# A change to a kernel

A Trainium2 kernel in raw Bass. Each change is traced through the code before it is run; then its result is given, and at the end why.

## The inputs

From the reference program:

~~~python
kernel_name = 'mk_hybrid_d1_jaxref_r8_b95f43'
~~~

The reference program's inputs, by name, type and shape:

~~~text
L0_attn_a_x: float32 [16, 256, 128]
L0_attn_a_Wq: float32 [128, 128]
L0_attn_a_Wk: float32 [128, 128]
L0_attn_a_Wv: float32 [128, 128]
L0_attn_a_Wbeta: float32 [64, 128]
L0_attn_a_bbeta: float32 [64]
L0_attn_a_Wmix: float32 [64, 128]
L0_attn_a_bmix: float32 [64]
L0_attn_a_Wout: float32 [128, 128]
L0_attn_a_bout: float32 [128]
L0_attn_a_ln_g: float32 [128]
L0_attn_a_ln_b: float32 [128]
L0_attn_b_Wq: float32 [128, 128]
L0_attn_b_bq: float32 [128]
L0_attn_b_Wk: float32 [128, 8]
L0_attn_b_bk: float32 [8]
L0_attn_b_Wv: float32 [128, 8]
L0_attn_b_bv: float32 [8]
L0_attn_b_Wo: float32 [128, 128]
L0_attn_b_bo: float32 [128]
L0_ffn_Wg: float32 [8, 128, 512]
L0_ffn_Wu: float32 [8, 128, 512]
L0_ffn_Wd: float32 [8, 512, 128]
~~~

## The kernel

This version passes the check below. Parts that the changes do not touch are left out, as marked.

~~~python
from collections import namedtuple
from contextlib import ExitStack
import numpy as np
import concourse.bass as bass
from concourse import mybir
F32 = mybir.dt.float32
F32R = mybir.dt.float32r
BF16 = mybir.dt.bfloat16
ALU = mybir.AluOpType
ACT = mybir.ActivationFunctionType
AX = mybir.AxisListType
P = 128
NSEQ, SEQ, C = 16, 256, 128
TOK = 512
SUB = TOK // P
NT = NSEQ * SEQ // TOK
SPT = TOK // SEQ
HA, DA, MA = 32, 4, 2
HB, DB = 16, 8
NE, FFN = 8, 512
# ... lines 21 to 24 left out
NG, NJ = 4, 4
RG = 32
MASKED = -1e30
UNITS = 12
# ... lines 29 to 34 stand in the diff
    eye = np.eye(P, dtype=np.float32)
    c["ident"] = eye
    pos = np.arange(SEQ, dtype=np.float32)
    inv = (1.0 / 10000.0 ** (np.arange(DA // 2, dtype=np.float32) / (DA // 2))).astype(np.float32)
    d = np.arange(P) // HA
    ang = pos[None, :] * inv[d % (DA // 2)][:, None]
# ... lines 41 to 83 left out
C_B = CPOS["cos_b"][0]
C_MASK = CPOS["mask_rows"][0]
# ... lines 86 to 113 stand in the diff
          ("stack", 1, 1): (15, 1, 2), ("sums", 0, 0): (20, 1, 2), ("sums", 0, 1): (21, 1, 2),
          ("ot", 0): (22, 1, 2), ("out", 0): (23, 1, 2), ("sums", 1, 0): (27, 1, 2), ("sums", 1, 1): (27, 2, 1),
          ("ot", 1): (28, 1, 2), ("out", 1): (29, 1, 2), "fturn": (33, 2, 2)}
# ... lines 117 to 123 left out
def side_cells():
# ... lines 125 to 134 left out
    for s in range(2 * NT):
        put(ffn_slot(s) + BACK_CELL[0], BACK_CELL[1], BACK_CELL[2], ("back", s))
    return found
CELLS, EARLIER, _seen = {}, {}, {}
for (_g, _point, _bank), _key in sorted(side_cells().items(), key=lambda x: x[0]):
    if _key not in CELLS.setdefault((_g, _point), []):
        CELLS[_g, _point].append(_key)
# ... lines 142 to 148 stand in the diff
def after(eng, sem, n):
    if n > 0:
        eng.wait_ge(sem, n)
def program(nc, a_x, a_Wq, a_Wk, a_Wv, a_Wbeta, a_bbeta, a_Wmix, a_bmix, a_Wout, a_bout, a_ln_g, a_ln_b,
            b_Wq, b_bq, b_Wk, b_bk, b_Wv, b_bv, b_Wo, b_bo, f_Wg, f_Wu, f_Wd, consts, out):
    ctx = ExitStack()
    with ctx:
        def sb(name, shape, dt=F32):
            return ctx.enter_context(nc.sbuf_tensor(name, shape, dt))
        def sem(name):
            return ctx.enter_context(nc.semaphore(name))
        def sems(prefix, names):
            return namedtuple(prefix, names)(*[sem(f"{prefix}_{n}") for n in names.split()])
        def spread(ap, n):
            return bass.AP(ap.tensor, ap.offset, [ap.ap[0], [0, n], ap.ap[1]])
        def r3(ap, n):
            return ap.rearrange("p (a b) -> p a b", a=n)
        psum = [ctx.enter_context(nc.psum_tensor(f"bank{i}", [P, 512], F32))[:, :] for i in range(4)]
        pair = ctx.enter_context(nc.psum_tensor("pair", [P, 2, 512], F32))[:, :, :]
        fbank = psum[0:3]
        dbank = psum[3]
        sbank = [pair[:, 0, :], pair[:, 1, :], ctx.enter_context(nc.psum_tensor("single", [P, 512], F32))[:, :]]
        abank = ctx.enter_context(nc.psum_tensor("abank", [P, 512], F32))[:, :]
        X = sb("X", [P, NT, SUB, C])
        CST = sb("CST", [P, C_MASK])
        def cst(name):
            at, w = CPOS[name]
# ... lines 176 to 182 left out
        GB = sb("GB", [P, 4, C])
# ... lines 184 to 186 left out
        BA = sb("BA", [P, 2, MA])
        BMIXD = sb("BMIXD", [P, 2])
        SELR = sb("SELR", [P, 2 * NJ + 4, P], F32R)
        MASKB = sb("MASKB", [P, 3, P], BF16)
        WBH = sb("WBH", [P, 4, P], F32R)
        WBL = sb("WBL", [P, 4, P], F32R)
        WVH = sb("WVH", [P, DB], F32R)
        WVL = sb("WVL", [P, DB], F32R)
        NormT = namedtuple("NormT", "ST MV VE RSTD NM NB")
        def norm_tiles(tag):
# ... lines 197 to 203 stand in the diff
        W = sb("W", [P, WRING, 2, 3, FFN], F32R)
# ... lines 205 to 211 stand in the diff
        kept_w = nc.dram_tensor("kept_w", [NE, P, 2 * 3 * FFN], F32)
        kept_sel = nc.dram_tensor("kept_sel", [P, len(SELS) * P], F32)
        arena = -(-nc.sbuf_base // 64) * 64
        at = {"now": arena}
        def take(name, *shape, dt=F32):
            t = nc.alloc_sbuf_tensor_at(name, [P, *shape], dt, offset=at["now"])
# ... lines 218 to 224 left out
        S = take("S", MA, 5, TOK)
# ... lines 226 to 230 left out
        R1 = take("R1", 2, TOK)
        R2 = take("R2", 2, TOK)
# ... lines 233 to 235 left out
        U = take("U", 2, TOK)
        EX = take("EX", 2, TOK)
        Y = here("Y", u_at, TOK)
        Z = here("Z", u_at + 4 * TOK, SUB, C)
        ZN = here("ZN", u_at + 8 * TOK, SUB, C)
        PQ = take("PQ", TOK)
        TB = take("TB", MA, TOK)
# ... lines 243 to 246 left out
        WS = take("WS", 2, 3, FFN)
# ... lines 248 to 262 left out
        KST = take("KST", TOK, dt=F32R)
# ... lines 264 to 273 left out
        b_end = at["now"]
        assert max(a_end, b_end) <= nc.sbuf_usable_end, (a_end, b_end, nc.sbuf_usable_end)
        ld = sems("ld", "x0 x1 x tables masks sel0 sel wa wb ba bb raw0 raw1")
        pr = sems("prep", "wt wtc la ones wb mask wout ba bmix bqkr bqk zero wh wl wld")
        kept = [sem(f"kept{i}") for i in range(WRING)]
# ... lines 279 to 285 stand in the diff
        F = sems("f", "gate up sil half mul hh hl hlv down ys back done")
        stored = sem("stored")
        def proj_done(t, name):
            return A.proj, len(PROJ) * t + PROJ.index(name) + 1
        def proj_read(t, name):
            if name in ROPED:
                return A.roped, 4 * t + ROPED.index(name) + 1
            if name in GATED:
                return A.gated, 3 * t + GATED.index(name) + 1
            return A.valued, DA * t + int(name[1]) + 1
# ... lines 296 to 304 left out
        def by_sub(ap):
            return ap.rearrange("p (s c) -> p s c", s=SUB)
# ... lines 307 to 326 stand in the diff
            else:
                eng.wait_ge(wfull[x % WRING], 16 * len([y for y in range(NE, x + 1) if y % WRING == x % WRING]))
        def consumed(key):
            if key[0] == "back":
                return F.done, key[1] + 1
# ... lines 332 to 371 left out
        def _(sp):
# ... lines 373 to 404 left out
            for x in range(NE, 2 * NT * NE):
# ... lines 406 to 410 left out
                sp.dma_start(w_slot(x), kept_w[x % NE]).then_inc(wfull[x % WRING], 16)
                if x % NE == 4 and x // NE > NT:
                    t = x // NE - NT - 1
                    sp.wait_ge(F.done, NT + t + 1)
                    sp.dma_start(o_tok[:, t], X[:, t, :, :]).then_inc(stored, 16)
            sp.wait_ge(F.done, 2 * NT)
            sp.dma_start(o_tok[:, NT - 1], X[:, NT - 1, :, :]).then_inc(stored, 16)
            sp.wait_ge(stored, 16 * NT)
        @block.gpsimd
        def _(g):
            def norm_rs(s, t, m):
                g.wait_ge(s.mv, SUB * (m + 1))
                after(g, s.rs, m)
                g.tensor_scalar(t.VE[:, :], t.MV[:, :, 1], LN_EPS, None, ALU.add).then_inc(s.ve, 1)
# ... lines 425 to 428 left out
                g.tensor_tensor(t.NM[:, :], t.MV[:, :, 0], t.RSTD[:, :], ALU.mult).then_inc(s.nm, 1)
                g.wait_ge(s.nm, m + 1)
                g.tensor_scalar(t.NB[:, :], t.NM[:, :], -1.0, None, ALU.mult).then_inc(s.nb, 1)
# ... lines 432 to 438 stand in the diff
                for k in ks:
# ... lines 440 to 490 stand in the diff
                    norm_rs(n_in, TIN, NT + t)
                if r == -12:
                    g.wait_ge(n_in.xn, SUB * (NT + t + 1))
                    if t == 0:
                        g.wait_ge(ld.bb, 48)
                    g.tensor_tensor(X[:, t, :, :], X[:, t, :, :], spread(GB[:, 3, :], SUB), ALU.add).then_inc(B.biased, 1)
                if r in (-6, -5):
# ... lines 498 to 504 left out
                    g.tensor_tensor(QK[:, i, :], B1[:, i, :], B2[:, i, :], ALU.add).then_inc((B.u_q, B.u_k)[i], 1)
# ... lines 506 to 517 stand in the diff
                half = DB // 2
# ... lines 519 to 521 left out
                if slot == first + 1:
                    g.tensor_copy(hd(1)[:, :, 0:half], wq[:, :, half:DB]).then_inc(pr.wb, 1)
                    g.tensor_copy(hd(1)[:, :, half:DB], wq[:, :, 0:half]).then_inc(pr.wb, 1)
                if slot == first + 2:
                    g.tensor_copy(hd(2), spread(WKB[:, :], HB)).then_inc(pr.wb, 1)
                if slot == first + 3:
                    g.tensor_copy(hd(3)[:, :, 0:half], spread(WKB[:, half:DB], HB)).then_inc(pr.wb, 1)
                    g.tensor_copy(hd(3)[:, :, half:DB], spread(WKB[:, 0:half], HB)).then_inc(pr.wb, 1)
# ... lines 530 to 533 left out
                if slot == first + 5:
                    g.wait_ge(pr.wb, 8)
                    g.tensor_tensor(WBL[:, :, :], WB[:, :, :], WBH[:, :, :].bitcast(F32),
                                    ALU.subtract).then_inc(pr.wb, 1)
                    g.tensor_tensor(WVL[:, :], WVB[:, :], WVH[:, :].bitcast(F32), ALU.subtract).then_inc(pr.wb, 1)
                if slot == first + 6:
                    g.wait_ge(ld.masks, 16)
                    for k in range(2):
                        g.tensor_copy(MASKB[:, k, :], MRAW[:, k, :]).then_inc(pr.mask, 1)
                    g.tensor_copy(MASKB[:, 2, :], ident).then_inc(pr.mask, 1)
# ... lines 544 to 547 left out
                if slot == first + 8:
                    br = lambda k: BQKR[:, k, :].rearrange("p (h d) -> p h d", d=DB)
                    bq = BRAW[:, 0:C].rearrange("p (h d) -> p h d", d=DB)
                    g.tensor_copy(BQKR[:, 0, :], BRAW[:, 0:C]).then_inc(pr.bqkr, 1)
                    g.tensor_copy(br(1)[:, :, 0:half], bq[:, :, half:DB]).then_inc(pr.bqkr, 1)
                    g.tensor_copy(br(1)[:, :, half:DB], bq[:, :, 0:half]).then_inc(pr.bqkr, 1)
# ... lines 554 to 560 stand in the diff
                    g.memset(VF[:, :, :], 0.0).then_inc(pr.zero, 1)
            g.memset(ONES[:, :], 1.0).then_inc(pr.ones, 1)
            g.memset(HALF[:, :], -0.5).then_inc(pr.ones, 1)
            g.wait_ge(ld.ba, 80)
# ... lines 565 to 571 stand in the diff
                for t, r in b_tiles(slot):
# ... lines 573 to 575 left out
        def _(act):
            def norm_apply(s, t, m, dst, src):
                act.wait_ge(s.nb, m + 1)
                for k in range(SUB):
                    act.activation(dst[:, k, :], src(k), ACT.Identity, bias=t.NB[:, k:k + 1],
                                   scale=t.RSTD[:, k:k + 1]).then_inc(s.xn, 1)
# ... lines 582 to 599 stand in the diff
                act.activation(XTH[:, s % 2, :], bank, ACT.Copy).then_inc(n_f.hi, 1)
            def in_hi(m, bank):
                act.wait_ge(n_in.tp, m + 1)
                if m < NT:
                    after(act, A.proj, len(PROJ) * m)
                else:
                    act.wait_ge(A.proj, len(PROJ) * NT)
                    after(act, B.v_ready, m - NT)
                act.activation(XH[:, :], bank, ACT.Copy).then_inc(n_in.hi, 1)
            def weights_hi(x):
                act.wait_ge((ld.raw0, ld.raw1)[x % 2], 48 * (x // 2 + 1))
                if x >= WRING:
                    act.wait_ge(F.down, FC * (x - WRING + 1))
# ... lines 613 to 655 stand in the diff
                act.wait_ge(B.t_ready, m + 1)
                if m >= PT_RING // 2:
                    act.wait_ge(B.pv, pv_of(m - PT_RING // 2))
                at = 2 * m % PT_RING
                act.activation(PT[:, at:at + 2, :], pair, ACT.Exp, scale=DB ** -0.5).then_inc(B.t_used, 1)
# ... lines 661 to 669 stand in the diff
                    i = r + 5
                    act.wait_ge((B.u_q, B.u_k)[i], t + 1)
                    after(act, B.kst_ready, t)
                    act.activation(QKH[:, i, :], QK[:, i, :], ACT.Copy).then_inc(B.hi, 1)
                for j, at in enumerate((-3, -2, -2, -1)):
                    if r == at:
                        act.wait_ge(B.st_ready, NJ * t + j + 1)
                        after(act, B.q2_ready, 4 * t)
                        act.activation(QST[:, j, :], sbank[B_CELL[f"qst{j}"][2]], ACT.Copy).then_inc(B.st_used, 1)
                if r == -1:
                    act.wait_ge(B.kst_ready, t + 1)
                    after(act, B.t_ready, 12 * t)
                    act.activation(KST[:, :], sbank[B_CELL["kst"][2]], ACT.Copy).then_inc(B.kst_used, 1)
# ... lines 683 to 707 left out
            for k in range(6):
                w = P if k in (0, 1, 2, 5) else HA * MA
                act.wait_ge(pr.wt, k + 1)
                act.activation(WT[:, k, 0:w], [*psum, *sbank][k][:, 0:w], ACT.Copy).then_inc(pr.wtc, 1)
            act.wait_ge(pr.ba, 1)
            act.activation(BA[:, :, :], abank[:, 0:2 * MA].rearrange("p (a m) -> p a m", a=2), ACT.Copy,
                           scale=0.5).then_inc(pr.ba, 1)
            act.wait_ge(pr.bmix, 2)
            for slot in range(G_FIRST, G_LAST + 1):
# ... lines 717 to 722 left out
                n = unit_of(slot - 1)
                if n is not None:
                    hidden_hi(n)
                for t, r in a_tiles(slot):
# ... lines 727 to 737 stand in the diff
                    act.wait_ge(pr.bqk, 1)
                    act.activation(BQK[:, :], abank[:, 0:4], ACT.Copy).then_inc(pr.bqk, 1)
        @block.tensor
        def _(pe):
            SQ, SL, SK, SKL, SKONE, SID = 0, 1, 2 * NJ, 2 * NJ + 1, 2 * NJ + 2, 2 * NJ + 3
# ... lines 743 to 746 left out
            def gate(n):
# ... lines 748 to 752 left out
                after(pe, F.mul, n - 1)
                w = x % WRING
                split_product(fbank[2 * n % 3], W[:, w, 0, 0, cols], W[:, w, 1, 0, cols], XTH[:, s % 2, :],
                              XTL[:, s % 2, :]).then_inc(F.gate, 1)
# ... lines 757 to 763 stand in the diff
            def down(n):
                s, x, cols = n // UNIT, n // FC, slice(n % FC * P, (n % FC + 1) * P)
                low_done(pe, n)
                if n % UNIT == 0:
                    after(pe, F.ys, s)
                w = x % WRING
                split_product(dbank, W[:, w, 0, 2, cols], W[:, w, 1, 2, cols], HH[:, n % HRING, :],
                              HL[:, n % HRING, :], start=(n % UNIT == 0),
                              stop=(n % UNIT == UNIT - 1)).then_inc(F.down, 1)
            def turn(s, m, dst, src):
                pe.wait_ge(s.xn, SUB * (m + 1))
                for k in range(SUB):
                    x = pe.transpose(dst[:, k * P:(k + 1) * P], src[:, k, :], ident)
                x.then_inc(s.tp, 1)
            def back(s, dst):
                pe.wait_ge(F.ys, s + 1)
# ... lines 780 to 802 left out
            def denominators(t, dst):
                pe.wait_ge(A.prod0, 5 * t + 1)
                pe.wait_ge(A.prod1, 5 * t + 1)
# ... lines 806 to 810 left out
                x.then_inc(A.den, 1)
            def weights(t, m, dst):
                pe.wait_ge(A.wgt, t + 1)
# ... lines 814 to 816 left out
                x.then_inc(A.rep, 1)
            def project_z(t, dst):
                pe.wait_ge(A.y, t + 1)
                for k in range(SUB):
                    cols = slice(k * P, (k + 1) * P)
                    x = pe.matmul(dst[:, cols], Y[:, cols], WOUT[:, :], start=True, stop=True)
# ... lines 823 to 829 stand in the diff
                    denominators(t, dst)
                elif name in ("rep0", "rep1"):
                    weights(t, int(name[3]), dst)
                elif name == "z":
# ... lines 834 to 836 left out
            def rows(t, b, i):
                if (b, i) == (0, 0):
                    pe.wait_ge(B.kst_used, t + 1)
                    pe.wait_ge(B.st_used, NJ * (t + 1))
# ... lines 841 to 843 left out
                ks = [KST[g * RG:(g + 1) * RG, b * SEQ:(b + 1) * SEQ] for g in groups]
# ... lines 845 to 852 left out
                else:
                    half = (units[0] - NG) % 2
# ... lines 855 to 862 left out
            def cols(t, b, i):
                n = SPT * t + b
                z, w = i // 3, i % 3
                q2 = Q2[:, b, 2 * z:2 * z + 2, :]
                if i == 0:
                    pe.wait_ge(B.q2_used, 2 * (n + 1))
                rg = lambda g: slice(g * RG, (g + 1) * RG)
                if w < 2:
# ... lines 871 to 874 left out
                    for x in range(2):
                        m = pe.matmul(r3(pair[:, x, :], 2)[:, :, 0:P], MASKB[:, 2, :], spread(MASKB[:, 1, :], 2),
                                      start=False, stop=True, skip_group_check=True)
                else:
                    key = lambda g: KST[rg(g), b * SEQ + P:(b + 1) * SEQ]
# ... lines 880 to 892 stand in the diff
                if not last:
# ... lines 894 to 905 left out
            def turn_sums(n, a, dst):
                pe.wait_ge(B.os, 2 * (n + 1))
                for j in range(NJ):
                    at = (j % 2) * SEQ + a * P
                    m = pe.transpose(dst[:, j * P:(j + 1) * P], OS[:, j // 2, at:at + P], ident)
                m.then_inc(B.turn, 1)
# ... lines 912 to 933 left out
            def project_b(t, i, dst):
                pe.wait_ge(n_in.lo, NT + t + 1)
                split_product(dst, WBH[:, i, :], WBL[:, i, :], XH[:, :], XL[:, :]).then_inc(B.proj, 1)
# ... lines 937 to 948 left out
            def key_stack(t, bk):
                pe.wait_ge(B.lo, 2 * (t + 1))
                pe.matmul(bk, SELR[:, SK, :], QKH[:, 1, :], start=True, stop=False)
                pe.matmul(bk, SELR[:, SKL, :], QKL[:, 1, :], start=False, stop=False)
# ... lines 953 to 959 stand in the diff
                    project_v(dst)
                elif name == "kst":
                    key_stack(t, dst)
                elif name == "fturn":
                    turn(n_f, NT + t, dst, XNF)
# ... lines 965 to 1040 left out
        def _(v):
            def norm_stats(s, t, m, src):
# ... lines 1043 to 1045 left out
                v.wait_ge(s.st, SUB * (m + 1))
# ... lines 1047 to 1049 left out
            def norm_lo(s, m, src, hi, lo):
                v.wait_ge(s.hi, m + 1)
                v.tensor_tensor(lo, src, hi.bitcast(F32), ALU.subtract).then_inc(s.lo, 1)
            def gated_half(n):
                gated = SG[:, n % 2, :]
                v.wait_ge(F.sil, n + 1)
                v.scalar_tensor_tensor(gated, gated, 1.0, fbank[2 * n % 3], ALU.add, ALU.mult).then_inc(F.half, 1)
# ... lines 1057 to 1073 stand in the diff
                v.tensor_tensor(x, x, by_sub(bank), ALU.add).then_inc(F.done, 1)
            def rope_part(t, k, name, table, dst):
                v.wait_ge(*proj_done(t, name))
                after(v, (A.u_k, A.u_q)[k], t)
                after(v, A.y, t)
# ... lines 1079 to 1099 stand in the diff
                                     ALU.add).then_inc(A.scan, 1)
            def product(t, c):
                v.wait_ge(A.scan, 10 * t + SCANS.index((0, c)) + 1)
                v.wait_ge(A.phi_q, t + 1)
                v.tensor_tensor(S[:, 0, c, :], S[:, 0, c, :], PQ[:, :], ALU.mult).then_inc(A.prod0, 1)
            def weighted(t, m):
                v.wait_ge(A.rs, 2 * t + m + 1)
                v.wait_ge(A.num, 2 * t + m + 1)
# ... lines 1108 to 1175 stand in the diff
                after(v, B.nml, 2 * (n - 1))
                v.wait_ge(B.row_ready, 6 * n + i + 1)
                k = ROW_PAIRS[i][0]
                if k < NG:
                    dst, src = NM[:, b, 0, NJ * k:NJ * (k + 2)], pair.rearrange("p x (j c) -> p (x j) c", j=NJ)
                else:
                    g, half = (k - NG) // 2, (k - NG) % 2
                    dst = r3(NM[:, b, 1, NJ * g:NJ * (g + 2)], 2)[:, :, 2 * half:2 * half + 2]
                    src = pair.rearrange("p x (j c) -> p x j c", j=2)
                v.tensor_reduce(dst, src, AX.X, ALU.max, negate=True).then_inc(B.row_used, 1)
# ... lines 1186 to 1273 left out
            for c in range(DA):
                v.tensor_copy(dh(4 + c), spread(hd(2)[:, c, :], DA)).then_inc(pr.la, 1)
            for m in range(MA):
                hm = WT[:, 3, 0:HA * MA].rearrange("p (h m) -> p m h", m=MA)
                v.tensor_copy(dh(8 + m), spread(hm[:, m, :], DA)).then_inc(pr.la, 1)
            hm = WT[:, 4, 0:HA * MA].rearrange("p (h m) -> p m h", m=MA)
            for b in range(SPT):
                dst = LA[:, 10 + b, :].rearrange("p (b m h) -> p b m h", b=SPT, m=MA)
                for m in range(MA):
                    v.tensor_tensor(dst[:, b, m, :], hm[:, m, :], hm[:, 1 - m, :], ALU.subtract).then_inc(pr.la, 1)
# ... lines 1284 to 1286 left out
            v.tensor_tensor(LAL[:, :, :], LA[:, :, :], LAH[:, :, :].bitcast(F32), ALU.subtract).then_inc(pr.la, 1)
            v.tensor_scalar(WOUT[:, :], WT[:, 5, :], 0.5, None, ALU.mult).then_inc(pr.wout, 1)
            v.wait_ge(pr.ba, 2)
            v.tensor_tensor(BMIXD[:, 0:1], BA[:, 1, 0:1], BA[:, 1, 1:2], ALU.subtract).then_inc(pr.bmix, 1)
            v.wait_ge(pr.bmix, 1)
            v.tensor_scalar(BMIXD[:, 1:2], BMIXD[:, 0:1], cst("sign"), None, ALU.mult).then_inc(pr.bmix, 1)
# ... lines 1293 to 1307 stand in the diff
                    side_a(t, r)
                for t, r in b_tiles(slot):
                    side_b(t, r)
                for s in range(2 * NT):
                    if slot == ffn_slot(s) + BACK_CELL[0]:
                        residual(s, sbank[BACK_CELL[2]])
# ... lines 1314 to 1321 stand in the diff
_INS = ["L0_attn_a_" + n for n in "x Wq Wk Wv Wbeta bbeta Wmix bmix Wout bout ln_g ln_b".split()] + \
       ["L0_attn_b_" + n for n in "Wq bq Wk bk Wv bv Wo bo".split()] + ["L0_ffn_" + n for n in "Wg Wu Wd".split()]
# ... lines 1324 to 1342 left out
~~~

## The check

Each version is built for the chip and then run in the instruction-level simulator with its race detector on. The run must end, and the outputs must be finite and agree with the reference within bounds. A version can fail by a data race, a semaphore race, a deadlock, NaN or inf, wrong values, a read of memory that it has not written, or a refusal by the build. The simulator fills memory that was never written with NaN and refuses most reads of bytes that still belong to an earlier tile.

## Change 1, to the kernel above

~~~diff
--- before.py
+++ after.py
@@ -29,6 +29,7 @@
 ROW_PAIRS = [(0, 1), (2, 3), (4, 6), (5, 7), (8, 10), (9, 11)]
 PT_RING = 8
 HRING = 4
+HFRING = 3
 WRING = 3
 def constants():
     c = {}
@@ -86,28 +87,29 @@
 C_SEL = CPOS["qhi_0"][0]
 SELS = [f"q{p}_{j}" for j in range(NJ) for p in ("hi", "lo")] + ["khi", "klo", "kone", "eye"]
 UNIT = NE * FC
-GAP = 6
-A_SHIFT = 1
+TANH = (NT - 1) * UNIT
+POOL_LOW = (0, 2, 4, 6, 8, 10, 12)
+GAP = 4
+A_SHIFT = -2
 B_LEAD = 36
-A_FIRST = -36
 LAG = 3
 def ffn_slot(s):
     return UNIT * s + (GAP if s >= NT else 0)
 def a_slot(t):
-    return ffn_slot(t - 1) + A_SHIFT if t else A_FIRST
+    return ffn_slot(t - 1) + A_SHIFT
 def b_slot(t):
     return ffn_slot(NT + t) - B_LEAD
 BQK_TILE = 4
 BQK_SLOT = a_slot(BQK_TILE) + 2
-G_FIRST = a_slot(0) - 12
+G_FIRST = a_slot(0) - 15
 G_LAST = ffn_slot(2 * NT - 1) + UNIT + LAG + 2
 def unit_of(g):
     s = g // UNIT if g < UNIT * NT else (g - GAP) // UNIT if g >= UNIT * NT + GAP else -1
     return UNIT * s + (g - ffn_slot(s)) if 0 <= s < 2 * NT else None
-A_CELL = {"turn": (-9, 2, 2), "k": (-6, 0, 0), "ks": (-6, 1, 1), "q": (-5, 0, 0), "qs": (-5, 1, 1), "b0": (-4, 0, 0),
-          "b1": (-4, 1, 1), "mx": (-3, 0, 0), "v0": (-3, 1, 1), "v1": (-2, 0, 0), "v2": (-2, 1, 1), "v3": (-1, 0, 0),
-          "den": (4, 0, 0), "rep0": (9, 0, 0), "rep1": (9, 1, 1), "z": (16, 2, 2), "fturn": (27, 2, 2)}
-NUM_POINT = ((10, 1), (14, 0))
+A_CELL = {"turn": (-12, 2, 1), "k": (-9, 1, 0), "ks": (-8, 1, 1), "b0": (-8, 2, 2), "q": (-7, 1, 0), "qs": (-6, 1, 1),
+          "b1": (-6, 2, 2), "mx": (-5, 1, 0), "v0": (1, 1, 0), "den": (3, 2, 1), "v1": (4, 1, 0), "v2": (6, 0, 0),
+          "rep0": (6, 1, 1), "rep1": (7, 1, 2), "v3": (8, 1, 0), "z": (20, 2, 2), "fturn": (31, 1, 2)}
+NUM_POINT = ((13, 1), (17, 1))
 B_CELL = {"turn": (-13, 1, 2), "q": (-8, 1, 0), "qs": (-8, 2, 1), "k": (-7, 1, 2), "ks": (-7, 2, 0), "v": (-5, 1, 0),
           "qst0": (-3, 1, 0), "qst1": (-3, 2, 1), "qst2": (-2, 1, 2), "qst3": (-2, 2, 0), "kst": (-1, 1, 1),
           ("stack", 0, 0): (8, 1, 2), ("stack", 0, 1): (9, 1, 2), ("stack", 1, 0): (14, 1, 2),
@@ -142,7 +144,7 @@
     if _seen.get(_bank) and _seen[_bank] not in EARLIER.setdefault(_key, []):
         EARLIER[_key].append(_seen[_bank])
     _seen[_bank] = _key
-PROJ = ["k", "ks", "q", "qs", "b0", "b1", "mx", "v0", "v1", "v2", "v3"]
+PROJ = ["k", "ks", "b0", "q", "qs", "b1", "mx", "v0", "v1", "v2", "v3"]
 ROPED, GATED = ["k", "ks", "q", "qs"], ["b0", "b1", "mx"]
 BPROJ = ["q", "qs", "k", "ks"]
 SCANS = [(0, 4), (1, 4), (0, 0), (0, 1), (0, 2), (0, 3), (1, 0), (1, 1), (1, 2), (1, 3)]
@@ -197,7 +199,7 @@
             return NormT(sb(f"ST_{tag}", [P, SUB, 6]), sb(f"MV_{tag}", [P, SUB, 2]),
                          *[sb(f"{n}_{tag}", [P, SUB]) for n in ("VE", "RSTD", "NM", "NB")])
         TIN, TZ, TF = norm_tiles("in"), norm_tiles("z"), norm_tiles("f")
-        XN = sb("XN", [P, SUB, C])
+        XN = sb("XN", [P, 2, SUB, C])
         XNF = sb("XNF", [P, SUB, C])
         XH = sb("XH", [P, TOK], F32R)
         XL = sb("XL", [P, TOK], F32R)
@@ -205,7 +207,7 @@
         XTH = sb("XTH", [P, 2, TOK], F32R)
         XTL = sb("XTL", [P, 2, TOK], F32R)
         SG = sb("SG", [P, 2, TOK])
-        HF = sb("HF", [P, HRING, TOK])
+        HF = sb("HF", [P, HFRING, TOK])
         HH = sb("HH", [P, HRING, TOK], F32R)
         HL = sb("HL", [P, HRING, TOK], F32R)
         YS = sb("YS", [P, TOK])
@@ -279,7 +281,7 @@
         wfull = [sem(f"wfull{i}") for i in range(WRING)]
         NORM = "st mv ve rs nm nb xn tp hi lo"
         n_in, n_z, n_f = sems("nin", NORM), sems("nz", NORM), sems("nf", NORM)
-        A = sems("a", "proj roped gated valued u_k u_q ex_k ex_q re_k re_q phi_k phi_q clip scaled beta scan prod0 prod1 num den dp rc wgt rep "
+        A = sems("a", "proj roped gated valued u_k u_q ex re phi_k phi_q clip scaled beta scan prod0 prod1 num den dp rc wgt rep "
                       "rs ay y xb z zsum zg zb done")
         B = sems("b", "proj roped half u_q u_k hi lo v_ready v_used st_ready st_used kst_ready kst_used row_ready row_used nmh nml "
                       "q2_ready q2_used t_ready t_used pv os turn ro o ot otc out biased done")
@@ -307,20 +309,18 @@
         def tiles(g, slot, lo, hi):
             return [(t, g - slot(t)) for t in range(NT) if lo <= g - slot(t) <= hi]
         def a_tiles(g):
-            return tiles(g, a_slot, -12, 30)
+            return tiles(g, a_slot, -15, 32)
         def b_tiles(g):
             return tiles(g, b_slot, -16, 35)
+        def on_pool(n):
+            return n >= NT * UNIT or n % UNIT in POOL_LOW
         def low_done(eng, n):
-            if n >= NT * UNIT:
-                eng.wait_ge(F.hl, n - NT * UNIT + 1)
-            elif n >= 0:
-                eng.wait_ge(F.hlv, n + 1)
+            if n >= 0:
+                eng.wait_ge(F.hl if on_pool(n) else F.hlv, len([m for m in range(n + 1) if on_pool(m) == on_pool(n)]))
         def split_done(eng, x):
-            if x < WRING:
-                eng.wait_ge(pr.wl, 3 * (x + 1))
-            else:
-                eng.wait_ge(pr.wl, 3 * WRING + 2 * (x - WRING + 1))
-                eng.wait_ge(pr.wld, x - WRING + 1)
+            if x > 0:
+                eng.wait_ge(pr.wl, 3 * x if x < WRING else 6 + 2 * (x - 2))
+            eng.wait_ge(pr.wld, 3 + max(0, x - 2))
         def w_ready(eng, x):
             if x < NE:
                 split_done(eng, x)
@@ -432,7 +432,7 @@
             def hidden_lo(n):
                 g.wait_ge(F.hh, n + 1)
                 after(g, F.down, n - HRING + 1)
-                g.tensor_tensor(HL[:, n % HRING, :], HF[:, n % HRING, :], HH[:, n % HRING, :].bitcast(F32),
+                g.tensor_tensor(HL[:, n % HRING, :], HF[:, n % HFRING, :], HH[:, n % HRING, :].bitcast(F32),
                                 ALU.subtract).then_inc(F.hl, 1)
             def weights_lo(x, ks):
                 g.wait_ge(pr.wh, x + 1)
@@ -440,51 +440,49 @@
                     g.tensor_tensor(W[:, x % WRING, 1, k, :], WS[:, x % 2, k, :], W[:, x % WRING, 0, k, :].bitcast(F32),
                                     ALU.subtract).then_inc(pr.wl, 1)
             def side_a(t, r):
-                if r == -11:
+                if r == -14:
                     norm_rs(n_in, TIN, t)
-                if r == 0:
+                if r == -9:
                     g.wait_ge(n_in.tp, t + 1)
-                    g.tensor_tensor(XN[:, :, :], XN[:, :, :], spread(GB[:, 2, :], SUB), ALU.add).then_inc(A.xb, 1)
-                if r in (-5, -4):
-                    k, name = (0, "k") if r == -5 else (1, "q")
-                    u = (A.u_k, A.u_q)[k]
-                    g.wait_ge(*proj_read(t, name))
+                    xn = XN[:, t % 2, :, :]
+                    g.tensor_tensor(xn, xn, spread(GB[:, 2, :], SUB), ALU.add).then_inc(A.xb, 1)
+                if r in (-6, -4):
+                    k, name = (0, "k") if r == -6 else (1, "q")
                     g.wait_ge(*proj_read(t, name + "s"))
                     after(g, (A.phi_k, A.phi_q)[k], t)
                     after(g, A.done, t)
-                    g.tensor_tensor(U[:, k, :], R1[:, k, :], R2[:, k, :], ALU.add).then_inc(u, 1)
-                if r == -2:
-                    g.wait_ge(*proj_read(t, "b0"))
+                    g.tensor_tensor(U[:, k, :], R1[:, k, :], R2[:, k, :], ALU.add).then_inc((A.u_k, A.u_q)[k], 1)
+                if r == -3:
                     g.wait_ge(*proj_read(t, "b1"))
                     g.tensor_scalar(TB[:, :, :], TB[:, :, :], 2 * BMAX - 1, 2 * BMIN - 1,
                                     ALU.min, ALU.max).then_inc(A.clip, 1)
-                if r == -1:
+                if r == -2:
                     g.wait_ge(A.clip, t + 1)
                     after(g, A.scan, 10 * t)
                     g.tensor_scalar(BETA[:, :, :], TB[:, :, :], 0.5, 0.5, ALU.mult, ALU.add).then_inc(A.scaled, 1)
                     g.wait_ge(A.scaled, t + 1)
                     g.memset(BETA[:, :, 0::SEQ], 0.0).then_inc(A.beta, 1)
-                for c, at in ((4, 2), (0, 7), (1, 10), (2, 11), (3, 12)):
+                for c, at in ((4, 2), (0, 13), (1, 14), (2, 15), (3, 16)):
                     if r == at:
                         g.wait_ge(A.scan, 10 * t + SCANS.index((1, c)) + 1)
                         g.wait_ge(A.phi_q, t + 1)
                         g.tensor_tensor(S[:, 1, c, :], S[:, 1, c, :], PQ[:, :], ALU.mult).then_inc(A.prod1, 1)
-                if r == 15:
+                if r == 19:
                     g.wait_ge(A.ay, 2 * (t + 1))
                     after(g, A.z, t)
                     g.tensor_tensor(Y[:, :], AY[:, 0, :], AY[:, 1, :], ALU.add).then_inc(A.y, 1)
-                if r == 19:
+                if r == 23:
                     norm_rs(n_z, TZ, t)
-                if r == 20:
+                if r == 24:
                     g.wait_ge(n_z.xn, SUB * (t + 1))
                     g.tensor_tensor(ZN[:, :, :], ZN[:, :, :], spread(GB[:, 0, :], SUB), ALU.mult).then_inc(A.zg, 1)
-                if r == 21:
+                if r == 25:
                     g.wait_ge(A.zg, t + 1)
                     g.tensor_tensor(ZN[:, :, :], ZN[:, :, :], spread(GB[:, 1, :], SUB), ALU.add).then_inc(A.zb, 1)
-                if r == 22:
+                if r == 26:
                     g.wait_ge(A.zb, t + 1)
                     g.tensor_tensor(X[:, t, :, :], X[:, t, :, :], ZN[:, :, :], ALU.add).then_inc(A.done, 1)
-                if r == 24:
+                if r == 29:
                     norm_rs(n_f, TF, t)
             def side_b(t, r):
                 if r == -15:
@@ -506,12 +504,10 @@
                 if r == 31:
                     norm_rs(n_f, TF, NT + t)
             def early(slot):
-                if slot in (A_FIRST - 7, A_FIRST - 3, A_FIRST + 3):
-                    weights_lo({A_FIRST - 7: 0, A_FIRST - 3: 1, A_FIRST + 3: 2}[slot], (0, 1, 2))
-                if 0 <= slot < UNIT and slot >= 7 and (slot - 7) % 4 < 2:
-                    x = WRING + (slot - 7) // 4
-                    if x < NE:
-                        weights_lo(x, ((slot - 7) % 4 * 2,))
+                if slot in (a_slot(0) + 3, a_slot(0) + 7):
+                    weights_lo(1 if slot == a_slot(0) + 3 else 2, (0, 1, 2))
+                if 8 <= slot < 8 + 4 * (NE - WRING) and slot % 4 < 2:
+                    weights_lo(WRING + (slot - 8) // 4, (slot % 4 * 2,))
                 first = 2 * UNIT
                 hd = lambda k: WB[:, k, :].rearrange("p (h d) -> p h d", d=DB)
                 wq = WQB[:, :].rearrange("p (h d) -> p h d", d=DB)
@@ -554,7 +550,7 @@
                     g.tensor_copy(br(2), spread(BRAW[:, C:], HB)).then_inc(pr.bqkr, 1)
                     g.tensor_copy(br(3)[:, :, 0:half], spread(BRAW[:, C + half:], HB)).then_inc(pr.bqkr, 1)
                     g.tensor_copy(br(3)[:, :, half:DB], spread(BRAW[:, C:C + half], HB)).then_inc(pr.bqkr, 1)
-                if slot == a_slot(NT - 1) + 2:
+                if slot == a_slot(NT - 1) + 10:
                     g.wait_ge(A.proj, len(PROJ) * NT)
                     g.memset(NMP[:, :, :, :, :].rearrange("p a b c d -> p (a b c d)").bitcast(F32),
                              0.0).then_inc(pr.zero, 1)
@@ -565,7 +561,7 @@
             g.wait_ge(pr.ones, 2)
             for slot in range(G_FIRST, G_LAST + 1):
                 n = unit_of(slot - 1)
-                if n is not None and n >= NT * UNIT:
+                if n is not None and on_pool(n):
                     hidden_lo(n)
                 for t, r in a_tiles(slot):
                     side_a(t, r)
@@ -582,18 +578,18 @@
             def gate_act(n):
                 act.wait_ge(F.gate, n + 1)
                 after(act, F.mul, n - 1)
-                if n < NT * UNIT:
+                if n < TANH:
                     act.activation(SG[:, n % 2, :], fbank[2 * n % 3], ACT.Silu).then_inc(F.sil, 1)
                 else:
                     act.activation(SG[:, n % 2, :], fbank[2 * n % 3], ACT.Tanh, scale=0.5).then_inc(F.sil, 1)
             def hidden_hi(n):
                 act.wait_ge(F.mul, n + 1)
                 after(act, F.down, n - HRING + 1)
-                act.activation(HH[:, n % HRING, :], HF[:, n % HRING, :], ACT.Copy).then_inc(F.hh, 1)
+                act.activation(HH[:, n % HRING, :], HF[:, n % HFRING, :], ACT.Copy).then_inc(F.hh, 1)
             def evacuate(s):
                 act.wait_ge(F.down, UNIT * (s + 1))
                 after(act, F.back, s)
-                act.activation(YS[:, :], dbank, ACT.Copy, scale=1.0 if s < NT else 0.5).then_inc(F.ys, 1)
+                act.activation(YS[:, :], dbank, ACT.Copy, scale=1.0 if s < NT - 1 else 0.5).then_inc(F.ys, 1)
             def ffn_hi(s, bank):
                 act.wait_ge(n_f.tp, s + 1)
                 after(act, F.up, UNIT * (s - 1))
@@ -613,43 +609,44 @@
                     act.wait_ge(kept[x % WRING], 16 * (x // WRING))
                 act.activation(W[:, x % WRING, 0, :, :], WS[:, x % 2, :, :], ACT.Copy).then_inc(pr.wh, 1)
             def side_a(t, r):
-                if r == -10:
+                if r == -13:
                     if t == 0:
                         act.wait_ge(ld.x0, 16)
-                    norm_apply(n_in, TIN, t, XN, lambda k: X[:, t, k, :])
-                if r == -8:
+                    norm_apply(n_in, TIN, t, XN[:, t % 2, :, :], lambda k: X[:, t, k, :])
+                if r == -11:
                     in_hi(t, sbank[A_CELL["turn"][2]])
+                if r in (-7, -5):
+                    m = (r + 7) // 2
+                    act.wait_ge(*proj_done(t, f"b{m}"))
+                    after(act, A.scaled, t)
+                    act.activation(TB[:, m, :], sbank[A_CELL[f"b{m}"][2]], ACT.Tanh, bias=BA[:, 0, m:m + 1],
+                                   scale=0.5).then_inc(A.gated, 1)
                 if r == -4:
-                    for k in range(2):
-                        act.wait_ge((A.u_k, A.u_q)[k], t + 1)
-                        after(act, (A.phi_k, A.phi_q)[k], t)
-                        act.activation(EX[:, k, :], U[:, k, :], ACT.Exp).then_inc((A.ex_k, A.ex_q)[k], 1)
-                    for k in range(2):
-                        act.wait_ge((A.ex_k, A.ex_q)[k], t + 1)
-                        act.activation(U[:, k, :], U[:, k, :], ACT.Relu).then_inc((A.re_k, A.re_q)[k], 1)
-                if r == -3:
-                    for m in range(MA):
-                        act.wait_ge(*proj_done(t, f"b{m}"))
-                        after(act, A.scaled, t)
-                        act.activation(TB[:, m, :], sbank[A_CELL[f"b{m}"][2]], ACT.Tanh, bias=BA[:, 0, m:m + 1],
-                                       scale=0.5).then_inc(A.gated, 1)
-                if r == -2:
                     act.wait_ge(*proj_done(t, "mx"))
                     after(act, A.wgt, t)
                     act.activation(MIX[:, :], sbank[A_CELL["mx"][2]][:, 0:SEQ], ACT.Tanh, bias=BMIXD[:, 1:2],
                                    scale=0.5).then_inc(A.gated, 1)
-                if r in (9, 10):
-                    m = r - 9
+                if r == -3:
+                    act.wait_ge(A.u_k, t + 1)
+                    act.wait_ge(A.u_q, t + 1)
+                    after(act, A.phi_k, t)
+                    after(act, A.phi_q, t)
+                    act.activation(EX[:, :, :], U[:, :, :], ACT.Exp).then_inc(A.ex, 1)
+                if r == -2:
+                    act.wait_ge(A.ex, t + 1)
+                    act.activation(U[:, :, :], U[:, :, :], ACT.Relu).then_inc(A.re, 1)
+                if r in (7, 8):
+                    m = r - 7
                     act.wait_ge(A.rep, 2 * t + m + 1)
                     after(act, A.ay, 2 * t)
                     act.activation(RS[:, m, :], sbank[A_CELL[f"rep{m}"][2]], ACT.Copy).then_inc(A.rs, 1)
-                if r == 20:
+                if r == 23:
                     after(act, A.done, t)
                     norm_apply(n_z, TZ, t, ZN, lambda k: Z[:, k, :])
-                if r == 25:
+                if r == 30:
                     after(act, n_f.tp, t)
                     norm_apply(n_f, TF, t, XNF, lambda k: X[:, t, k, :])
-                if r == 28:
+                if r == 32:
                     ffn_hi(t, sbank[A_CELL["fturn"][2]])
             def exps(n, i):
                 m = 6 * n + i
@@ -661,9 +658,9 @@
             def side_b(t, r):
                 if r == -14:
                     after(act, n_in.tp, NT + t)
-                    if t == 0:
-                        act.wait_ge(A.zsum, NT)
-                    norm_apply(n_in, TIN, NT + t, XN, lambda k: X[:, t, k, :])
+                    if t < 2:
+                        act.wait_ge(A.zsum, NT - 1 + t)
+                    norm_apply(n_in, TIN, NT + t, XN[:, t % 2, :, :], lambda k: X[:, t, k, :])
                 if r == -13:
                     in_hi(NT + t, sbank[B_CELL["turn"][2]])
                 if r in (-5, -4):
@@ -727,11 +724,11 @@
                     side_a(t, r)
                 for t, r in b_tiles(slot):
                     side_b(t, r)
-                if slot in (A_FIRST - 8, A_FIRST - 4, A_FIRST + 2):
-                    weights_hi({A_FIRST - 8: 0, A_FIRST - 4: 1, A_FIRST + 2: 2}[slot])
-                if 6 <= slot < 6 + 4 * (NE - WRING) and (slot - 6) % 4 == 0:
-                    weights_hi(WRING + (slot - 6) // 4)
-                if slot == a_slot(NT - 1) + 3:
+                if slot in (a_slot(0) - 8, a_slot(0) - 1, a_slot(0) + 3):
+                    weights_hi({-8: 0, -1: 1, 3: 2}[slot - a_slot(0)])
+                if 7 <= slot < 7 + 4 * (NE - WRING) and slot % 4 == 3:
+                    weights_hi(WRING + (slot - 7) // 4)
+                if slot == a_slot(NT - 1) + 11:
                     act.wait_ge(pr.zero, 2)
                     act.activation(VF[:, :, DB], ONES[:, 0:SUB], ACT.Copy).then_inc(pr.zero, 1)
                 if slot == BQK_SLOT + 1:
@@ -757,7 +754,7 @@
             def up(n):
                 s, x, cols = n // UNIT, n // FC, slice(n % FC * P, (n % FC + 1) * P)
                 after(pe, F.sil, n)
-                after(pe, F.half, n - NT * UNIT)
+                after(pe, F.half, n - TANH)
                 w = x % WRING
                 split_product(fbank[(2 * n + 1) % 3], W[:, w, 0, 1, cols], W[:, w, 1, 1, cols], XTH[:, s % 2, :],
                               XTL[:, s % 2, :]).then_inc(F.up, 1)
@@ -823,7 +820,7 @@
                 x.then_inc(A.z, 1)
             def a_cell(t, name, dst):
                 if name == "turn":
-                    turn(n_in, t, dst, XN)
+                    turn(n_in, t, dst, XN[:, t % 2, :, :])
                 elif name in PROJ:
                     project(t, name, dst)
                 elif name == "den":
@@ -880,13 +877,17 @@
                     for x in range(2):
                         pe.matmul(pair[:, x, 0:SEQ], key(2 * x), q2[rg(2 * x), :, P:SEQ], start=True, stop=False,
                                   skip_group_check=True).then_inc(B.half, 1)
+                    part = lambda x, i: r3(pair[:, x, i * SEQ:(i + 1) * SEQ], 2)
                     for x in range(2):
-                        pe.matmul(r3(pair[:, x, :], NJ), MASKB[:, 2, :], spread(MASKB[:, 1, :], NJ), start=False,
-                                  stop=False, skip_group_check=True)
+                        pe.matmul(part(x, 0), MASKB[:, 2, :], spread(MASKB[:, 1, :], 2), start=False, stop=False,
+                                  skip_group_check=True)
                     pe.wait_ge(B.half, 4 * n + 2 * (z + 1))
                     for x in range(2):
-                        m = pe.matmul(pair[:, x, SEQ:2 * SEQ], key(2 * x + 1), q2[rg(2 * x + 1), :, P:SEQ],
-                                      start=False, stop=True, skip_group_check=True)
+                        pe.matmul(pair[:, x, SEQ:2 * SEQ], key(2 * x + 1), q2[rg(2 * x + 1), :, P:SEQ],
+                                  start=False, stop=False, skip_group_check=True)
+                    for x in range(2):
+                        m = pe.matmul(part(x, 1), MASKB[:, 2, :], spread(MASKB[:, 1, :], 2), start=False, stop=True,
+                                      skip_group_check=True)
                 m.then_inc(B.t_ready, 1)
             def values(n, b, z, last):
                 m = 6 * n + 3 * z
@@ -953,7 +954,7 @@
                 pe.matmul(bk, SELR[0:1, SKONE, :], ONESR[:, :], start=False, stop=True).then_inc(B.kst_ready, 1)
             def b_cell(t, name, dst):
                 if name == "turn":
-                    turn(n_in, NT + t, dst, XN)
+                    turn(n_in, NT + t, dst, XN[:, t % 2, :, :])
                 elif name in BPROJ:
                     project_b(t, BPROJ.index(name), dst)
                 elif name == "v":
@@ -1057,17 +1058,17 @@
             def hidden_lo(n):
                 v.wait_ge(F.hh, n + 1)
                 after(v, F.down, n - HRING + 1)
-                v.tensor_tensor(HL[:, n % HRING, :], HF[:, n % HRING, :], HH[:, n % HRING, :].bitcast(F32),
+                v.tensor_tensor(HL[:, n % HRING, :], HF[:, n % HFRING, :], HH[:, n % HRING, :].bitcast(F32),
                                 ALU.subtract).then_inc(F.hlv, 1)
             def hidden(n):
-                low_done(v, n - HRING)
+                low_done(v, n - HFRING)
                 gated = SG[:, n % 2, :]
-                if n >= NT * UNIT:
-                    v.wait_ge(F.half, n - NT * UNIT + 1)
+                if n >= TANH:
+                    v.wait_ge(F.half, n - TANH + 1)
                 else:
                     v.wait_ge(F.sil, n + 1)
                 v.wait_ge(F.up, n + 1)
-                v.tensor_tensor(HF[:, n % HRING, :], gated, fbank[(2 * n + 1) % 3], ALU.mult).then_inc(F.mul, 1)
+                v.tensor_tensor(HF[:, n % HFRING, :], gated, fbank[(2 * n + 1) % 3], ALU.mult).then_inc(F.mul, 1)
             def residual(s, bank):
                 v.wait_ge(F.back, s + 1)
                 x = X[:, s % NT, :, :]
@@ -1079,21 +1080,21 @@
                 v.tensor_tensor(seqs(dst), seqs(sbank[A_CELL[name][2]]), spread(cst(table), SPT),
                                 ALU.mult).then_inc(A.roped, 1)
             def phi(t, k):
-                v.wait_ge((A.re_k, A.re_q)[k], t + 1)
+                v.wait_ge(A.re, t + 1)
                 if k == 1:
                     after(v, A.prod0, 5 * t)
                     after(v, A.prod1, 5 * t)
                 v.scalar_tensor_tensor(KV[:, 4, :] if k == 0 else PQ[:, :], EX[:, k, :], 1.0, U[:, k, :],
                                        ALU.min, ALU.add).then_inc((A.phi_k, A.phi_q)[k], 1)
             def keyed(t, c):
+                after(v, A.scan, 10 * t)
                 v.wait_ge(A.phi_k, t + 1)
                 v.wait_ge(*proj_done(t, f"v{c}"))
                 v.tensor_tensor(KV[:, c, :], KV[:, 4, :], sbank[A_CELL[f"v{c}"][2]],
                                 ALU.mult).then_inc(A.valued, 1)
             def scan(t, m, c):
                 v.wait_ge(A.beta, t + 1)
-                if c < 4:
-                    v.wait_ge(*proj_read(t, f"v{c}"))
+                v.wait_ge(*(proj_read(t, f"v{c}") if c < DA else (A.phi_k, t + 1)))
                 after(v, A.den, t)
                 after(v, A.num, 2 * t)
                 v.tensor_tensor_scan(S[:, m, c, :], BETA[:, m, :], KV[:, c, :], 0.0, ALU.mult,
@@ -1108,68 +1109,64 @@
                 after(v, A.y, t)
                 v.tensor_tensor(AY[:, m, :], RS[:, m, :], abank, ALU.mult).then_inc(A.ay, 1)
             def side_a(t, r):
-                if r == -12:
+                if r == -15:
                     if t < 2:
                         v.wait_ge((ld.x0, ld.x1)[t], 16)
                     else:
                         v.wait_ge(ld.x, 16 * (NT - 2))
                     norm_stats(n_in, TIN, t, lambda i: X[:, t, i, :])
+                if r == -11:
+                    norm_lo(n_in, t, sbank[A_CELL["turn"][2]], XH[:, :], XL[:, :])
                 if r == -8:
-                    norm_lo(n_in, t, sbank[A_CELL["turn"][2]], XH[:, :], XL[:, :])
+                    rope_part(t, 0, "k", "cos_a", R1[:, 0, :])
+                if r == -7:
+                    rope_part(t, 0, "ks", "sin_a", R2[:, 0, :])
                 if r == -6:
-                    rope_part(t, 0, "k", "cos_a", R1[:, 0, :])
-                    rope_part(t, 0, "ks", "sin_a", R2[:, 0, :])
+                    rope_part(t, 1, "q", "cos_a", R1[:, 1, :])
                 if r == -5:
-                    rope_part(t, 1, "q", "cos_a", R1[:, 1, :])
                     rope_part(t, 1, "qs", "sin_a", R2[:, 1, :])
-                if r == -3:
+                if r == -1:
                     after(v, A.scan, 10 * t)
                     phi(t, 0)
-                if r == -2:
-                    keyed(t, 0)
                     phi(t, 1)
-                    keyed(t, 1)
-                if r == -1:
-                    keyed(t, 2)
-                if r == 0:
-                    keyed(t, 3)
-                for c, at in ((4, 1), (0, 3), (1, 5), (2, 8), (3, 9)):
-                    if r == at and c == 4:
-                        scan(t, 1, 4)
+                for c, at in enumerate((2, 5, 7, 9)):
+                    if r == at:
+                        keyed(t, c)
+                for c, at in ((4, 2), (0, 9), (1, 11), (2, 11), (3, 12)):
                     if r == at:
                         product(t, c)
-                for (m, c), at in zip(SCANS, (0, None, 2, 3, 4, 5, 6, 9, 10, 11)):
+                for (m, c), at in zip(SCANS, (0, 1, 3, 6, 8, 10, 12, 13, 14, 15)):
                     if r == at:
                         scan(t, m, c)
-                if r == 6:
+                if r == 4:
                     v.wait_ge(A.den, t + 1)
                     v.tensor_scalar(DP[:, :], sbank[A_CELL["den"][2]][:, 0:SEQ], DEN_EPS, None,
                                     ALU.add).then_inc(A.dp, 1)
-                if r == 7:
                     v.wait_ge(A.dp, t + 1)
                     v.reciprocal(RC[:, :], DP[:, :]).then_inc(A.rc, 1)
-                if r == 8:
+                if r == 5:
                     v.wait_ge(A.rc, t + 1)
                     v.wait_ge(*proj_read(t, "mx"))
                     after(v, A.rep, 2 * t)
                     v.scalar_tensor_tensor(WGT[:, :], MIX[:, :], 1.0, RC[:, :], ALU.add,
                                            ALU.mult).then_inc(A.wgt, 1)
-                if r == 11:
+                if r == 16:
                     weighted(t, 0)
-                if r == 14:
+                if r == 18:
                     weighted(t, 1)
-                if r == 17:
+                if r == 21:
                     v.wait_ge(A.z, t + 1)
                     v.wait_ge(A.xb, t + 1)
                     after(v, n_z.xn, SUB * t)
-                    v.tensor_tensor(Z[:, :, :], XN[:, :, :], by_sub(sbank[A_CELL["z"][2]]), ALU.add).then_inc(A.zsum, 1)
-                if r == 18:
+                    v.tensor_tensor(Z[:, :, :], XN[:, t % 2, :, :], by_sub(sbank[A_CELL["z"][2]]),
+                                    ALU.add).then_inc(A.zsum, 1)
+                if r == 22:
                     v.wait_ge(A.zsum, t + 1)
                     norm_stats(n_z, TZ, t, lambda i: Z[:, i, :])
-                if r == 23:
+                if r == 28:
                     v.wait_ge(A.done, t + 1)
                     norm_stats(n_f, TF, t, lambda i: X[:, t, i, :])
-                if r == 28:
+                if r == 32:
                     norm_lo(n_f, t, sbank[A_CELL["fturn"][2]], XTH[:, t % 2, :], XTL[:, t % 2, :])
             def maxima(t, b, i):
                 n = SPT * t + b
@@ -1293,15 +1290,15 @@
             v.wait_ge(pr.la, 19)
             for slot in range(G_FIRST, G_LAST + 1):
                 n = unit_of(slot)
-                if n is not None and n >= NT * UNIT:
+                if n is not None and n >= TANH:
                     gated_half(n)
                 for t, r in b_tiles(slot):
                     for b in range(SPT):
                         if r in ROWS_AT[b]:
                             maxima(t, b, ROWS_AT[b].index(r))
-                before = unit_of(slot - 2)
-                if before is not None and before < NT * UNIT:
-                    hidden_lo(before)
+                old = unit_of(slot - 2)
+                if old is not None and not on_pool(old):
+                    hidden_lo(old)
                 if n is not None:
                     hidden(n)
                 for t, r in a_tiles(slot):
@@ -1314,8 +1311,13 @@
                 if slot == b_slot(0) - 17:
                     v.wait_ge(pr.bqk, 2)
                     v.wait_ge(pr.zero, 3)
-                if 7 <= slot < 7 + 4 * (NE - WRING) and (slot - 7) % 4 == 0:
-                    x = WRING + (slot - 7) // 4
+                if slot == a_slot(0) - 4:
+                    v.wait_ge(pr.wh, 1)
+                    for k in range(3):
+                        v.tensor_tensor(W[:, 0, 1, k, :], WS[:, 0, k, :], W[:, 0, 0, k, :].bitcast(F32),
+                                        ALU.subtract).then_inc(pr.wld, 1)
+                if 8 <= slot < 8 + 4 * (NE - WRING) and slot % 4 == 0:
+                    x = WRING + (slot - 8) // 4
                     v.wait_ge(pr.wh, x + 1)
                     v.tensor_tensor(W[:, x % WRING, 1, 1, :], WS[:, x % 2, 1, :], W[:, x % WRING, 0, 1, :].bitcast(F32),
                                     ALU.subtract).then_inc(pr.wld, 1)
~~~

### Trace

1. Hunks in order.
 - Constants: `HFRING = 3`, `TANH`, `POOL_LOW`, `GAP` 4, `a_slot(t) = ffn_slot(t - 1) - 2`, new `A_CELL`/`NUM_POINT`, `A_FIRST` removed.
 - `PROJ` reordered.
 - `XN` becomes [P,2,SUB,C]; `HF` goes from 4 to 3 slots.
 - Semaphores `ex_k ex_q re_k re_q` become `ex re`.
 - `on_pool`, `low_done`, `split_done` rewritten.
 - GpSimd: `side_a` retimed, `early` weight splits, NMP memset later.
 - ScalarE: Silu/Tanh boundary, `evacuate` scale, whole-tile Exp/Relu, `weights_hi` slots, XN waits.
 - TensorE: `up` wait, XN index, mask order in `cols`.
 - VectorE: `hidden`, `phi`, `keyed`, `scan`, `side_a`, loop head, `wld` splits.

2. Space. HF loses 512*4 = 2048 B per partition and XN gains 4*128*4 = 2048 B. The sum is zero. Two semaphores fewer.

3. Slots. UNIT = 8*4 = 32. `a_slot(0)` = -34, `G_FIRST` = -49 and the first r is -15, so it is covered. `a_slot(7)` = 190; `ffn_slot(8)` = 260, `b_slot(0)` = 224. The last A action is r=32, inside `tiles(..., -15, 32)`.

4. Does PE issue the projections in PROJ order? Cells: k(-9), ks(-8,1), b0(-8,2), q(-7), qs(-6,1), b1(-6,2), mx(-5), v0(1), v1(4), v2(6), v3(8). This is the new list, and the next tile's k is at r=23. The counts hold. Act reads b0, b1, mx at -7, -5, -4, matching GATED; v ropes k, ks, q, qs in ROPED order. Dropping the wait on "k" before "ks" (or b0 before b1) loses nothing: the larger count on the same semaphore comes from the same strict-FIFO engine.

5. Bank reuse against consumers.
 - Bank 0: k (v -8), q -7 (v -6), mx -5 (act -4), v0 1 (v 2), v1 4 (v 5), v2 6 (v 7), v3 8 (v 9).
 - Bank 1: turn -12 (act and v -11), ks -8 (v -7), qs -6 (v -5), den 3 (v 4), rep0 6 (act 7).
 - Bank 2: b0 -8 (act -7), b1 -6 (act -5), rep1 7 (act 8), z 20 (v 21), fturn 31 (32).
 Each consumer slot precedes the next writer. `BACK_CELL` is left out, so its meeting with these cells cannot be traced.

6. Handover at tile 7. z is at slot 210, read by v in 211; B's turn writes bank 2 at 211 point 1. fturn is at 221, read in 222; qst2 writes at 222 point 1. Can PE wait for a v action that itself follows `hidden(n)`, which needs `up(n)` of that slot? In the passing code v2 sat at (-2,1,1) and waited for `keyed(t, 0)` in v's slot -2, after `hidden`. Point 1 must therefore follow `up`. No cycle.

7. U/EX. GpSimd makes U at -6 and -4, Exp at -3 waits `A.u_k` and `A.u_q`, Relu waits `A.ex`, `phi` waits `A.re`. Z lies on U[1] and ZN on EX[0]. Next tile's U at -6 is this tile's r=26, where `A.done` is produced; `side_a` runs the older tile first, and `after(g, A.done, t)` holds the U write. Exp inherits that through u_k. Ordered.

8. Scans. keyed 2, 5, 7, 9 precede scans (0,c) at 3, 6, 8, 10; products 9, 11, 11, 12 follow them. scan(·,4) now waits `A.phi_k`. At r=2 product(4) reads the scan of r=0, and prod1 of c=4 needs count 10t+2, reached at r=1. den at (3,2) needs the first of each product, still c=4. prod1 at 13 to 16 matches scans at 12 to 15; numerators at 13 and 17, with weighted at 16 and 18. `keyed` gained `after(v, A.scan, 10 * t)` for KV overwrite. Closed.

9. XN double buffer. Act writes XN[t%2] at -13 with only the `nb` wait. Is v's zsum read of tile t-2 ordered before it? `nb` comes from `norm_stats(t)` on v at -15, which is 49 in t-2's time, after 21; that zsum itself waited `A.xb`, which waited tp. For B, t=0 waits zsum ≥ 7 (tile 6, slot 0) and t=1 waits 8 (tile 7, slot 1). Later ones wait tp. Closed.

10. HF/HL. `hidden(n)` writes HF[n%3] after `low_done(v, n-3)`. For n=3: member 0 is on the pool, count 1 on `F.hl`. For n=4: member 1 is on v, count 1 on `F.hlv`, issued in slot 3. For n=259: member 256 is pool, because n ≥ 256; its count is 57 = 8*7+1. GpSimd issues it in slot(256)+1, no cycle. The act read of HF precedes hl through `F.hh`. HL writes wait `F.down`, n-3, covering the ring of four across both engines.

11. Tanh from n=224. gated_half increments `F.half`; `up(n)` overwrites gate(n-1)'s bank and waits half ≥ n-224, which is gates 224..n-1. `hidden` waits n-223. Scale 0.5 is applied for s ≥ 7. Consistent.

12. Weight splits. x=0: three `wld` on v at slot -38, after wh at -42. x=1, 2: wl 3 and 6. x=3: wl 8, wld 4; x=7: wl 16, wld 8. Producers: g at 8, 9, ..., 24, 25; v at 8, 12, ..., 24; act hi at 7, 11, ..., 23. k=0 and 2 on g and 1 on v cover all three. Act x=3 needs four downs, the fourth at PE slot 6. gate 12 needs x=3, ready by slot 9. The WS reload lines are left out, as are other possible users of `A_FIRST`.

13. `cols` w=2. key(2x) with start clears the bank's bits; the mask adds on the first half. key(2x+1) without start meets clear bits on the second half and overwrites, then the mask adds, as the Trainium skill's PSUM page states. Shapes [P,2,128] agree. Does the new trailing mask collide with key(2x+1)'s row tile? That PSUM page names different row tiles as the danger. The mask uses all rows, including the one key(2x+1) occupies, so it cannot run beside it; the `B.half` wait between the two key row tiles stays.

14. NMP memset at slot 200 waits proj 88; v3 of tile 7 is at 198. Act at 201, v's `pr.zero` 3 at 207. No cycle. B's arena writes against A.done, now at slot 216, rest on waits in left-out lines; if v waits for `A.done` there, GpSimd's A work in 216 depends only on earlier slots.

15. n_z: GpSimd and act share r=23; GpSimd needs v r=22 and, of act, only earlier work, so act merely stalls.

16. No fault is traced. The riskiest new access is the HF write in a ring of three, closed by `low_done(v, n - HFRING)`. The remaining doubt is the unseen back cell and the arena handover. The forecast is a pass.

Verdict before the run: it passes the check (chance of passing: 77 in 100).

### Result

The version passed the check. It also gave the right result on a Trainium2 chip.

## Why change 1 passed

A near version failed with a data race:

~~~text
RaceCondition: Single-core race (core 0)
READ(KV_52) without proper synchronization with prior op WRITE(KV_52) which is DVE instruction #40, but this READ is only synchronized with DVE instructions through #36.
Prior Instruction I-17125 : DVE TensorScalarPtr wait:S[a_re]>=1 out=[dt.float32@KV_52_set+2048:[[2560, 128], [1, 512]]] in=[dt.float32@EX_61_set:[[1024, 128], [1, 512]], 1, dt.float32@U_60_set:[[1024, 128], [1, 512]]] op0=AluOpType.min reverse0=False op1=AluOpType.add reverse1=False apply_transpose=False is_tensor_scalar_addr=False is_scalar_tensor_tensor=True is_tensor_tensor_scan=False negate_second_output=False  update:S[a_phi_k]++1
[cut]
~~~

From that version to this one:

~~~diff
--- before.py
+++ after.py
@@ -1095,6 +1095,5 @@
             def scan(t, m, c):
                 v.wait_ge(A.beta, t + 1)
-                if c < 4:
-                    v.wait_ge(*proj_read(t, f"v{c}"))
+                v.wait_ge(*(proj_read(t, f"v{c}") if c < DA else (A.phi_k, t + 1)))
                 after(v, A.den, t)
                 after(v, A.num, 2 * t)
~~~

The place most easily broken is the first read of `KV[:, 4, :]` by the scan. `phi(t, 0)` writes it on VectorE at r=-1, and `scan(t, 0, 4)` reads it on the same engine at r=0. In the kernel before the change, `keyed` stood between them: it waits `A.phi_k`, and the scan of c=4 came after `keyed(t, 0)`, so VectorE had already observed the write. Change 1 moves `keyed` to r=2, 5, 7, 9, after that scan, so this wait no longer comes first.

The line that keeps it right is `v.wait_ge(*(proj_read(t, f"v{c}") if c < DA else (A.phi_k, t + 1)))`.

The near version kept `if c < 4:` and so made no wait for the write of `KV[:, 4, :]` on c=4. Its message names the write: a DVE instruction with min then add, waiting `S[a_re]>=1`, updating `S[a_phi_k]`, writing KV at an offset of 2048 elements, which is 4*512, slot 4. The reader was synchronized only through DVE instruction #36, and the write is #40. The reader is cut from the message, but the one line that differs changes only the scans of c=4, and the first of them is `scan(0, 0, 4)`.

Rule, from the message: program order on VectorE does not order such a read. The VectorE page agrees that the DRAIN does not make a same-engine read-after-write safe.

The trace in hindsight. The forecast was right. Step 8 decided it: "scan(·,4) now waits `A.phi_k`" names the deciding line, but does not say that `keyed` used to supply that wait and now comes after the scan.

Step 13's "it cannot run beside it" rests on no line or page; the pass leaves the chip question of two row tiles in one bank to the chip run, which gave the right result.



Step 5 (`BACK_CELL`), step 12 (WS reloads, other `A_FIRST` users) and step 14 (arena handover) rested on left-out lines; the pass settles these for the check.

To carry over. When a retiming moves a VectorE instruction past another on the same engine, list the waits it used to make first, and check that each later reader of a VectorE-written tile still makes, or comes after, a wait that covers the write, or an explicit drain of VectorE.
